# A change to a kernel

A Trainium2 kernel in raw Bass. Each change is traced through the code before it is run; then its result is given, and at the end why.

## The inputs

From the reference program:

~~~python
kernel_name = 'mk_adaln_ffn_d2_seqx_r2_0e5e32'
~~~

The reference program's inputs, by name, type and shape:

~~~text
x: float32 [32, 128, 1024]
itok_B_1_198: int32 [32]
itok_B_0_6: int32 [32]
L0_cond_weights: float32 [200, 128, 128]
L0_ffn_gate_w: float32 [64, 1024]
L0_ffn_wg: float32 [64, 1024, 384]
L0_ffn_wu: float32 [64, 1024, 384]
L0_ffn_wd: float32 [64, 384, 1024]
L1_cond_W: float32 [1024, 1024]
L1_cond_A: float32 [8, 16, 1024]
L1_cond_Bm: float32 [8, 1024, 16]
L1_cond_scalings: float32 [8]
L1_ffn_base_w: float32 [1024, 1024]
L1_ffn_base_b: float32 [1024]
L1_ffn_router_w: float32 [8, 1024]
L1_ffn_router_b: float32 [8]
L1_ffn_lora_A: float32 [8, 1024, 16]
L1_ffn_lora_B: float32 [8, 16, 1024]
~~~

## The kernel

This version passes the check below. Parts that the changes do not touch are left out, as marked.

~~~python
from contextlib import ExitStack
import concourse.bass as bass
from concourse import mybir
F32 = mybir.dt.float32
F32R = mybir.dt.float32r
BF16 = mybir.dt.bfloat16
I32 = mybir.dt.int32
ALU = mybir.AluOpType
ACT = mybir.ActivationFunctionType
AX_X = mybir.AxisListType.X
P = 128
NB = 32
D = 1024
E = 64
I = 384
CAP = 256
TOK = NB * P
ROW = D + E
NA = 8
R = 16
NX = D + NA + NA * R
CG = [(0, 384), (384, 768), (768, NX)]
UN = 1536
NRAW = 4
NHL = 8
NY = 4
ZMIN = -87.8
# ... lines 28 to 37 stand in the diff
    out_r = out.rearrange("b c t -> (b c) t")
    w0_r = w0.rearrange("s c d -> (s c) d")
    yd = nc.dram_tensor("yd", (TOK + 2 * P, ROW), F32, kind="Internal").ap()
    acc = nc.dram_tensor("accd", (TOK + 2 * P, D), F32, kind="Internal").ap()
    tab = nc.dram_tensor("tabd", (E * NB + 1, P), F32, kind="Internal").ap()
    tab_v = tab[0:E * NB, :].rearrange("(e i) t -> i e t", i=NB)
    with ExitStack() as ctx:
        def sb(name, shape, dt, stack=None):
            return (stack or ctx).enter_context(nc.sbuf_tensor(name, shape, dt))
        def sem(name):
            return ctx.enter_context(nc.semaphore(name))
        ps = ctx.enter_context(nc.psum_tensor("ps", [P, 8, 512], F32))
        def bank(b, a=0, z=512, p=P):
            return ps[0:p, b, a:z]
        ident = sb("ident", [P, P], F32)
        tri = sb("tri", [P, P], BF16)
        ones = sb("ones", [P, P], BF16)
        slot = sb("slot", [P, 2], F32)
# ... lines 56 to 62 left out
        laR = sb("laR", [P, 8, NA, R], F32)
        bmR = sb("bmR", [P, 8, NA, R], F32)
        moe = ExitStack()
        raw = sb("raw", [P, NRAW, UN], F32, moe)
# ... lines 67 to 79 stand in the diff
        adi = sb("adi", [P, NB], I32, rt)
# ... lines 81 to 96 stand in the diff
        XL = sb("XL", [P, 2, 2, 8, P], F32R, moe)
        sil = sb("sil", [P, 2, I], F32, moe)
# ... lines 99 to 126 stand in the diff
        rb = sb("rb", [P, NA], F32)
        xaH = sb("xaH", [P, 2, 2 * P], F32R)
        xaL = sb("xaL", [P, 2, 2 * P], F32R)
        lg2 = sb("lg2", [P, NA], F32)
# ... lines 131 to 134 left out
        e2 = sb("e2", [P, 2, NA], F32)
        g2 = sb("g2", [P, NA], F32)
        sm2 = sb("sm2", [P, 2], F32)
        gate = sb("gate", [P, NA], F32)
# ... lines 139 to 141 left out
        osb = sb("osb", [P, 3, D], F32)
        d_small, d_bc, d_gw, d_la = sem("d_small"), sem("d_bc"), sem("d_gw"), sem("d_la")
        d_z = sem("d_z")
# ... lines 145 to 156 stand in the diff
        s_f, s_fh, s_fl = sem("s_f"), sem("s_fh"), sem("s_fl")
        s_sl, s_hp, s_out, s_tok, s_wc = sem("s_sl"), sem("s_hp"), sem("s_out"), sem("s_tok"), sem("s_wc")
        d_g = [sem(f"d_g{i}") for i in range(2)]
        d_xg = [sem(f"d_xg{i}") for i in range(2)]
        d_sc = sem("d_sc")
        d_bw = [sem(f"d_bw{i}") for i in range(2)]
        d_wr = [sem(f"d_wr{i}") for i in range(2)]
        s_bf, s_bh, s_bl, s_wh, s_wl = sem("s_bf"), sem("s_bh"), sem("s_bl"), sem("s_wh"), sem("s_wl")
        s_m, s_mh, s_ml = sem("s_m"), sem("s_mh"), sem("s_ml")
        d_ab, d_bi = sem("d_ab"), sem("d_bi")
        d_x1 = [sem(f"d_x1{i}") for i in range(6)]
        d_o = [sem(f"d_o{i}") for i in range(3)]
        s_at, s_ath, s_atl, s_lbh, s_lbl = sem("s_at"), sem("s_ath"), sem("s_atl"), sem("s_lbh"), sem("s_lbl")
        s_xf, s_xh, s_xl = sem("s_xf"), sem("s_xh"), sem("s_xl")
        s_xa, s_xah, s_xal = sem("s_xa"), sem("s_xah"), sem("s_xal")
        s_mm, s_z2, s_e2, s_mg, s_mt, s_mth, s_mtl = [sem(n) for n in ("s_mm", "s_z2", "s_e2", "s_mg", "s_mt", "s_mth", "s_mtl")]
        s_lo, s_fin, s_pb, s_pad = sem("s_lo"), sem("s_fin"), sem("s_pb"), sem("s_pad")
        units, pos = [], {}
# ... lines 175 to 183 left out
        def unit_src(n):
            k, e = units[n]
            h = 0 if k[1] == "A" else UN
# ... lines 187 to 191 left out
        def wait_retired(eng, n):
            k, e = units[n]
            if k[0] == "d":
# ... lines 195 to 200 stand in the diff
        for e in range(E):
            if e + 1 < E:
# ... lines 203 to 207 left out
            return ap1.rearrange("(a n) -> a n", a=1).to_broadcast([P, n])
        block = ctx.enter_context(nc.Block())
# ... lines 210 to 216 stand in the diff
                              scal[a:a + 1].rearrange("(a n) -> a n", a=1).to_broadcast([R, 1])).then_inc(d_bc, 16)
            def load_unit(n):
# ... lines 219 to 232 stand in the diff
                        eng.wait_ge(d_as[i % 4], 16 * (i // 4))
                    eng.dma_start(xt[:, i % 4, :], x_r[i * P:(i + 1) * P, :]).then_inc(d_x[i % 4], 16)
                if i == 3:
# ... lines 236 to 287 stand in the diff
                    eng.dma_start(out_r[(t - 6) * P:(t - 5) * P, :], osb[:, t % 3, :]).then_inc(d_o[t % 3], 16)
                if t < NB:
                    eng.dma_start(x1[:, t % 6, :], acc[t * P:(t + 1) * P, :]).then_inc(d_x1[t % 6], 16)
# ... lines 291 to 293 left out
        def _(eng):
            ch = Count(eng, s_pc)
            eng.memset(ident[:, :], 0.0)
            eng.memset(ones[:, :], 1.0)
            ch.link(eng.memset(tri[:, :], 1.0))
            eng.affine_select(out=ident[:, :], in_=ident[:, :], compare_op=ALU.not_equal, fill=1.0,
                              base=0, pattern=[[-1, P]], channel_multiplier=1)
            eng.affine_select(out=tri[:, :], in_=tri[:, :], compare_op=ALU.is_ge, fill=0.0,
                              base=0, pattern=[[1, P]], channel_multiplier=-1)
            eng.iota(pf[:, :], [[0, 1]], base=0, channel_multiplier=1, allow_small_or_imprecise_dtypes=True)
            eng.iota(slot[:, :], [[P, 2]], base=0, channel_multiplier=1, allow_small_or_imprecise_dtypes=True)
            eng.iota(dum[:, :], [[P, 2]], base=TOK, channel_multiplier=1, allow_small_or_imprecise_dtypes=True)
            eng.iota(e32[:, :, :], [[0, 2], [NB, E]], base=0, channel_multiplier=0,
# ... lines 307 to 324 stand in the diff
                for c in range(2):
                    eng.indirect_dma_start(G[:, e % 2, c, :], None, tab,
                                           bass.IndirectOffsetOnAxis(ap=rowi[:, c * E + e:c * E + e + 1], axis=0))\
                       .then_inc(d_g[e % 2], 16)
            def gather_x(e):
# ... lines 330 to 333 left out
                for c in range(2):
                    eng.indirect_dma_start(Xg[:, e % 2, c, :], None, yd,
                                           bass.IndirectOffsetOnAxis(ap=toki[:, c * E + e:c * E + e + 1], axis=0))\
                       .then_inc(d_xg[e % 2], 16)
            def scatter(e):
                if e >= 1:
                    eng.wait_ge(d_sc, 32 * e)
                for c in range(2):
                    eng.wait_ge(s_out, 4 * e + 2 * c + 2)
# ... lines 343 to 356 left out
            eng.wait_ge(d_sc, 32 * E)
            eng.wait_ge(d_bi, 32)
            for t in range(NB):
                eng.wait_ge(d_x1[t % 6], 16 * (t // 6 + 1))
                eng.wait_ge(s_xf, 2 * (t + 1))
                eng.tensor_tensor(x1[:, t % 6, :], x1[:, t % 6, :], bias[:, :], ALU.add).then_inc(s_pb, 1)
        @block.tensor
        def _(eng):
# ... lines 365 to 371 stand in the diff
                eng.wait_ge(d_x[i % 4], 16 * (i // 4 + 1))
# ... lines 373 to 379 stand in the diff
                for f in range(2):
                    n = 2 * i + f
                    if n >= 2:
                        eng.wait_ge(s_yT, n - 1)
                    for q in range(4):
                        k = 4 * f + q
                        mm = eng.transpose(bank(2 + f, q * P, (q + 1) * P), yrow[:, i % NY, k * P:(k + 1) * P],
                                           ident[:, :])
                    mm.then_inc(s_T, 1)
            def logits(i):
                if i == 0:
# ... lines 391 to 397 stand in the diff
            def counts(i):
                eng.wait_ge(s_mask, 2 * i + 2)
# ... lines 400 to 409 stand in the diff
                    condition(i)
                if 1 <= i <= NB:
# ... lines 412 to 416 left out
            def turn_x(e, j):
                q = fq[("x", e, j)]
                c, h = divmod(j, 2)
                if j == 0:
                    eng.wait_ge(d_xg[e % 2], 32 * (e // 2 + 1))
# ... lines 422 to 428 stand in the diff
                    mm = eng.transpose(bank(6 + q % 2, r * P, (r + 1) * P), Xg[:, e % 2, c, k * P:(k + 1) * P],
                                       ident[:, :])
                mm.then_inc(s_f, 1)
            def turn_h(e, c):
# ... lines 433 to 435 left out
                for j in range(3):
                    mm = eng.transpose(bank(6 + q % 2, j * P, (j + 1) * P), prod[:, c, j, :], ident[:, :])
                mm.then_inc(s_f, 1)
            def up(e):
# ... lines 440 to 442 left out
                for k in range(8):
                    half = "A" if k < 4 else "B"
                    n = pos[("u" + half, e)]
                    if k % 4 == 0:
                        eng.wait_ge(s_L, n + 1)
                    o = (k % 4) * I
                    gs, us = (n - 1) % NHL, n % NHL
                    for c in range(2):
                        ops = [(XH, HR, gs, 0), (XH, HR, us, 1), (XH, LR, gs, 0), (XH, LR, us, 1),
                               (XL, HR, gs, 0), (XL, HR, us, 1)]
                        for m, (X, Wt, s, g) in enumerate(ops):
                            mm = eng.matmul(bank(2 * c + g, 0, I), X[:, e % 2, c, k, :], Wt[:, s, o:o + I],
# ... lines 455 to 459 left out
            def down(e):
                eng.wait_ge(s_fl, fq[("h", e, 1)] + 1)
                eng.wait_ge(s_L, pos[("dB", e)] + 1)
                for c in range(2):
                    for h in range(2):
                        o = 4 * e + 2 * c + h
                        if o >= 2:
                            eng.wait_ge(s_out, o - 1)
                        for j in range(3):
# ... lines 469 to 471 left out
                            for m, (X, Wt) in enumerate([(hH, HR), (hL, HR), (hH, LR)]):
                                mm = eng.matmul(bank(4 + h), X[:, c, j, :], Wt[:, s, f:f + 512],
                                                start=(j == 0 and m == 0), stop=(j == 2 and m == 2))
                        mm.then_inc(s_dn, 1)
            for j in range(4):
                turn_x(0, j)
            for e in range(E):
                up(e)
                if e >= 1:
                    down(e - 1)
# ... lines 482 to 504 stand in the diff
                eng.wait_ge(s_wl, k + 1)
                if k >= 2:
                    eng.wait_ge(s_ml, k - 1)
                b0 = 3 * (k % 2)
                for q in range(8):
                    for m, (X, Y) in enumerate([(WH, BH), (WH, BL), (WL, BH)]):
                        for g, (a, z) in enumerate(CG):
                            mm = eng.matmul(bank(b0 + g, 0, z - a), X[:, k % 2, q, :], Y[:, q, a:z],
                                            start=(q == 0 and m == 0), stop=(q == 7 and m == 2))
                mm.then_inc(s_m, 1)
            eng.wait_ge(d_ab, 32)
            for f in range(2):
                for r in range(4):
                    k = 4 * f + r
                    mm = eng.transpose(bank(6 + f, r * P, (r + 1) * P), ar[:, k * P:(k + 1) * P], ident[:, :])
                mm.then_inc(s_at, 1)
            def turn_t(t, f):
# ... lines 522 to 528 left out
                for r in range(4):
                    k = 4 * f + r
                    mm = eng.transpose(bank(6, r * P, (r + 1) * P), x1[:, t % 6, k * P:(k + 1) * P], ident[:, :])
# ... lines 532 to 561 left out
            for t in range(NB):
# ... lines 563 to 570 left out
                for k in range(9):
# ... lines 572 to 577 left out
                    for m, (X, Y) in enumerate(ops):
                        for n, (a, z) in enumerate(CG):
                            mm = eng.matmul(bank(b0 + n, 0, z - a), X, Y[:, k, a:z],
                                            start=(k == 0 and m == 0), stop=(k == 8 and m == 2))
                    if k == 8:
                        mm.then_inc(s_mm, 1)
# ... lines 584 to 594 left out
        def _(eng):
            def evac_y(i):
                if i >= NY:
                    eng.wait_ge(d_ys[i % NY], 16 * (i // NY))
# ... lines 599 to 625 stand in the diff
                if n >= NHL:
                    wait_retired(eng, n - NHL)
                eng.activation(HR[:, n % NHL, :], raw[:, n % NRAW, :], ACT.Copy).then_inc(s_H, 1)
            def high_x(e, j):
# ... lines 630 to 632 left out
                eng.activation(XH[:, e % 2, c, 4 * h:4 * h + 4, :], bank(6 + q % 2), ACT.Copy).then_inc(s_fh, 1)
            def high_h(e, c):
                q = fq[("h", e, c)]
                eng.wait_ge(s_f, q + 1)
                eng.activation(hH[:, c, :, :], bank(6 + q % 2, 0, I), ACT.Copy).then_inc(s_fh, 1)
# ... lines 638 to 653 left out
            for e in range(E + 1):
# ... lines 655 to 674 left out
                    split("dB", e)
                if e >= 1:
# ... lines 677 to 684 stand in the diff
                eng.wait_ge(s_bf, n + 1)
                if n == 0:
                    eng.activation(BH[:, :, D:D + NA], bank(6, 0, 64).rearrange("p (q a) -> p q a", q=8), ACT.Copy)\
                       .then_inc(s_bh, 1)
# ... lines 689 to 704 stand in the diff
                eng.activation(MH[:, k, 0:768].rearrange("p (g n) -> p g n", g=2), ps[:, b0:b0 + 2, 0:384], ACT.Copy)
                eng.activation(MH[:, k, 768:NX], bank(b0 + 2, 0, NX - 768), ACT.Copy).then_inc(s_mh, 1)
            high_w(0)
            high_w(1)
            for k in range(9):
                high_m(k)
# ... lines 711 to 717 stand in the diff
            def high_t(t, f):
                eng.wait_ge(s_xf, 2 * t + f + 1)
                g, o = t // 2, (t % 2) * P
                eng.activation(xTH[:, g % 2, 4 * f:4 * f + 4, o:o + P], bank(6).rearrange("p (k n) -> p k n", k=4),
                               ACT.Copy).then_inc(s_xh, 1)
            def high_a(g):
                eng.wait_ge(s_xa, g + 1)
                for o in range(2):
                    b = 2 * g + o
                    eng.activation(xaH[:, g % 2, o * P:(o + 1) * P], bank(7, o * P, (o + 1) * P), ACT.Copy,
                                   scale=mk[:, b:b + 1]).then_inc(s_xah, 1)
            def exp2(t):
# ... lines 730 to 732 left out
                eng.activation(e2[:, t % 2, :], z2[:, 0:NA], ACT.Exp).then_inc(s_e2, 1)
# ... lines 734 to 756 left out
        def _(eng):
            ch = Count(eng, s_dv)
# ... lines 759 to 765 stand in the diff
            eng.wait_ge(s_gt, 1)
            eng.tensor_copy(gT[:, :, 0:E], bank(4).rearrange("p (k e) -> p k e", k=8)).then_inc(s_gte, 1)
            eng.wait_ge(d_bc, 16 * 9)
            ch.link(eng.tensor_scalar(mkt[:, 0, :], adi[:, :], -float(R), pf[:, 0:1], ALU.mult, ALU.add))
            ch.link(eng.tensor_scalar(mkt[:, 1, :], mkt[:, 0, :], 0.0, scp[:, 0:1], ALU.is_ge, ALU.mult))
            eng.scalar_tensor_tensor(mk[:, :], mkt[:, 0, :], R - 0.5, mkt[:, 1, :], ALU.is_le, ALU.mult)
            def evac_t(i, f):
                eng.wait_ge(s_T, 2 * i + f + 1)
# ... lines 774 to 821 stand in the diff
            eng.engine_nop().then_inc(s_idx, 1)
            def split(k, e):
                n = pos[(k, e)]
                eng.wait_ge(s_H, n + 1)
                eng.tensor_tensor(LR[:, n % NHL, :], raw[:, n % NRAW, :], HR[:, n % NHL, :].bitcast(F32),
                                  ALU.subtract).then_inc(s_L, 1)
            def low_x(e, j):
# ... lines 829 to 831 left out
                eng.tensor_tensor(XL[:, e % 2, c, 4 * h:4 * h + 4, :].rearrange("p k n -> p (k n)"),
                                  bank(6 + q % 2),
                                  XH[:, e % 2, c, 4 * h:4 * h + 4, :].rearrange("p k n -> p (k n)").bitcast(F32),
                                  ALU.subtract).then_inc(s_fl, 1)
# ... lines 836 to 871 left out
            for e in range(E + 1):
# ... lines 873 to 887 left out
                if e < E:
                    product(e, 0)
# ... lines 890 to 895 stand in the diff
            for n in range(17):
                eng.wait_ge(s_bh, n + 2)
                if n == 0:
                    ins = eng.tensor_tensor(BL[:, :, D:D + NA], bank(6, 0, 64).rearrange("p (q a) -> p q a", q=8),
                                            BH[:, :, D:D + NA].bitcast(F32), ALU.subtract)
# ... lines 901 to 912 stand in the diff
                eng.wait_ge(s_mh, k + 1)
                b0 = 3 * (k % 2)
                eng.tensor_tensor(ML[:, k, 0:768].rearrange("p (g n) -> p g n", g=2), ps[:, b0:b0 + 2, 0:384],
                                  MH[:, k, 0:768].rearrange("p (g n) -> p g n", g=2).bitcast(F32), ALU.subtract)
                eng.tensor_tensor(ML[:, k, 768:NX], bank(b0 + 2, 0, NX - 768), MH[:, k, 768:NX].bitcast(F32),
                                  ALU.subtract).then_inc(s_ml, 1)
            low_w(0)
            low_w(1)
            for k in range(9):
                low_m(k)
# ... lines 923 to 929 stand in the diff
                eng.tensor_tensor(ATL[:, 4 * f:4 * f + 4, :].rearrange("p k n -> p (k n)"), bank(6 + f),
                                  ATH[:, 4 * f:4 * f + 4, :].rearrange("p k n -> p (k n)").bitcast(F32),
                                  ALU.subtract).then_inc(s_atl, 1)
            def low_t(t, f):
# ... lines 934 to 936 left out
                eng.tensor_tensor(xTL[a], bank(6).rearrange("p (k n) -> p k n", k=4), xTH[a].bitcast(F32),
                                  ALU.subtract).then_inc(s_xl, 1)
            def low_a(g):
                for o in range(2):
# ... lines 941 to 943 left out
                    eng.scalar_tensor_tensor(xaL[a], bank(7, o * P, (o + 1) * P), mk[:, b:b + 1], xaH[a].bitcast(F32),
                                             ALU.mult, ALU.subtract).then_inc(s_xal, 1)
# ... lines 946 to 1021 left out
~~~

## The check

Each version is built for the chip and then run in the instruction-level simulator with its race detector on. The run must end, and the outputs must be finite and agree with the reference within bounds. A version can fail by a data race, a semaphore race, a deadlock, NaN or inf, wrong values, a read of memory that it has not written, or a refusal by the build. The simulator fills memory that was never written with NaN and refuses most reads of bytes that still belong to an earlier tile. The race detector takes semaphore waits and drains, with what follows from them, as order. Queue order serves between TensorE's matmuls and transposes, except in the row-tile case below; on another engine it does not order a compute instruction's write after an earlier compute instruction's read, whatever the distance. It also counts as data races, when nothing orders them, two engines on one PSUM bank and 32-partition quadrant, reads included; two matmuls from different row tiles of one tiling mode into one bank and quadrant; and two Pool instructions in which different Q7 cores both read or both write the same 16 partitions, the cores being counted from each operand's start partition. A wait on an engine's compute instruction covers its earlier compute instructions. Most reads of SBUF or PSUM bytes last written under another tensor's name are refused, padding included.

## Change 1, to the kernel above

~~~diff
--- before.py
+++ after.py
@@ -28,10 +28,12 @@
 class Count:
     def __init__(self, eng, sem):
         self.eng, self.sem, self.n = eng, sem, 0
-    def link(self, ins):
+    def mark(self, ins):
         self.n += 1
         ins.then_inc(self.sem, 1)
-        self.eng.wait_ge(self.sem, self.n)
+        return self.n
+    def link(self, ins):
+        self.eng.wait_ge(self.sem, self.mark(ins))
 def adaln_ffn_kernel(nc, x, cond, adap, w0, gate_w, wg, wu, wd, W, A, Bm, scal,
                      base_w, base_b, router_w, router_b, lora_A, lora_B, out):
     x_r = x.rearrange("b c t -> (b c) t")
@@ -67,13 +69,15 @@
         HR = sb("HR", [P, NHL, UN], F32R, moe)
         LR = sb("LR", [P, NHL, UN], F32R, moe)
         rt = ExitStack()
-        wall = sb("wall", [P, NB, P], F32, rt)
+        wall = sb("wall", [P, 16, P], F32, rt)
         xt = sb("xt", [P, 4, D], F32, rt)
-        yrow = sb("yrow", [P, NY, ROW], F32, rt)
+        yrow = sb("yrow", [P, NY, D], F32, rt)
+        wy = sb("wy", [P, NB, E], F32, rt)
         yT = sb("yT", [P, 2, 8, P], F32, rt)
         gT = sb("gT", [P, 8, P], F32, rt)
-        gw = sb("gw", [E, D], F32, rt)
-        zrow = sb("zrow", [P, ROW], F32, rt)
+        gw = raw[0:E, 0, 0:D]
+        ZW = ROW // 4
+        zrow = sb("zrow", [P, ZW], F32, rt)
         e32 = sb("e32", [P, 2, E], F32, rt)
         tacc = sb("tacc", [P, 2, E], F32, rt)
         condi = sb("condi", [P, NB], I32, rt)
@@ -81,16 +85,19 @@
         cidx = sb("cidx", [P, NB], I32, rt)
         scp = sb("scp", [P, 1], F32, rt)
         mkt = sb("mkt", [P, 3, NB], F32, rt)
-        m8 = sb("m8", [P, 2, 8], F32, rt)
-        zz = sb("zz", [P, 2, E], F32, rt)
-        zr = sb("zr", [P, 2, E], F32, rt)
-        eb = sb("eb", [P, 2, E], F32, rt)
-        wm = sb("wm", [P, 2, E], F32, rt)
-        sm = sb("sm", [P, 2, 2], F32, rt)
-        mask = sb("mask", [P, 2, E], BF16, rt)
-        macc = sb("macc", [P, 3, E], BF16, rt)
-        ct = sb("ct", [E, 2, P], F32, rt)
-        cb = sb("cb", [P, 2, E], F32, rt)
+        lgs = sb("lgs", [P, 4, E], F32, rt)
+        m8 = sb("m8", [P, 4, 8], F32, rt)
+        z8 = sb("z8", [P, 4, 8], F32, rt)
+        zz = sb("zz", [P, 4, E], F32, rt)
+        zr = sb("zr", [P, 4, E], F32, rt)
+        eb = sb("eb", [P, 4, E], F32, rt)
+        wm = sb("wm", [P, 4, E], F32, rt)
+        sm = sb("sm", [P, 4], F32, rt)
+        rc = sb("rc", [P, 4], F32, rt)
+        mask = sb("mask", [P, 4, E], BF16, rt)
+        macc = sb("macc", [P, 4, E], BF16, rt)
+        ct = sb("ct", [E, 4, P], F32, rt)
+        cb = sb("cb", [P, 4, E], F32, rt)
         rt.close()
         Xg = sb("Xg", [P, 2, 2, ROW], F32, moe)
         XH = sb("XH", [P, 2, 2, 8, P], F32R, moe)
@@ -99,28 +106,27 @@
         prod = sb("prod", [P, 2, 3, P], F32, moe)
         hH = sb("hH", [P, 2, 3, P], F32R, moe)
         hL = sb("hL", [P, 2, 3, P], F32R, moe)
-        ot = sb("ot", [P, 2, D], F32, moe)
         G = sb("G", [P, 2, 2, P], F32, moe)
         Gj = sb("Gj", [P, P], F32, moe)
         cnt = sb("cnt", [P, 2], F32, moe)
+        ot = sb("ot", [P, 2, D], F32, moe)
         moe.close()
+        x1 = sb("x1", [P, 6, D], F32)
         MH = sb("MH", [P, 9, NX], F32R)
         ML = sb("ML", [P, 9, NX], F32R)
         pre = ExitStack()
+        WH = sb("WH", [P, 2, 8, P], F32R, pre)
+        WL = sb("WL", [P, 2, 8, P], F32R, pre)
         BH = sb("BH", [P, 8, NX], F32R, pre)
         BL = sb("BL", [P, 8, NX], F32R, pre)
-        bw = sb("bw", [P, 2, D], F32, pre)
-        wr = sb("wr", [P, 2, 8, P], F32, pre)
-        WH = sb("WH", [P, 2, 8, P], F32R, pre)
-        WL = sb("WL", [P, 2, 8, P], F32R, pre)
         pre.close()
-        x1 = sb("x1", [P, 6, D], F32)
+        ar, lb = x1[:, 4, :], x1[:, 5, :]
+        def wr(k):
+            return x1[:, 2 + k % 2, :].rearrange("p (q d) -> p q d", q=8)
         xTH = sb("xTH", [P, 2, 8, 2 * P], F32R)
         xTL = sb("xTL", [P, 2, 8, 2 * P], F32R)
-        ar = sb("ar", [P, D], F32)
         ATH = sb("ATH", [P, 8, P], F32R)
         ATL = sb("ATL", [P, 8, P], F32R)
-        lb = sb("lb", [P, D], F32)
         lbH = sb("lbH", [P, D], F32R)
         lbL = sb("lbL", [P, D], F32R)
         bias = sb("bias", [P, D], F32)
@@ -145,12 +151,14 @@
         d_x = [sem(f"d_x{i}") for i in range(4)]
         d_as = [sem(f"d_as{i}") for i in range(4)]
         d_ys = [sem(f"d_ys{i}") for i in range(NY)]
-        d_ts = [sem(f"d_ts{i}") for i in range(2)]
+        d_ts = [sem(f"d_ts{i}") for i in range(4)]
+        d_wy = sem("d_wy")
+        s_lgc = sem("s_lgc")
         d_w = [sem(f"d_w{i}") for i in range(4)]
         s_pc, s_cst, s_cidx, s_dv, s_zr = sem("s_pc"), sem("s_cst"), sem("s_cidx"), sem("s_dv"), sem("s_zr")
         s_gt, s_gte = sem("s_gt"), sem("s_gte")
         s_Y, s_yr, s_T, s_yT, s_lg = sem("s_Y"), sem("s_yr"), sem("s_T"), sem("s_yT"), sem("s_lg")
-        s_z, s_e, s_rt, s_wy, s_mask, s_cum = sem("s_z"), sem("s_e"), sem("s_rt"), sem("s_wy"), sem("s_mask"), sem("s_cum")
+        s_z, s_e, s_wy, s_mask, s_cum = sem("s_z"), sem("s_e"), sem("s_wy"), sem("s_mask"), sem("s_cum")
         s_cte, s_cb, s_idx = sem("s_cte"), sem("s_cb"), sem("s_idx")
         d_raw = [sem(f"d_raw{i}") for i in range(NRAW)]
         s_H, s_L, s_k, s_dn = sem("s_H"), sem("s_L"), sem("s_k"), sem("s_dn")
@@ -195,6 +203,7 @@
                 eng.wait_ge(s_dn, 4 * (e + 1))
             else:
                 eng.wait_ge(s_k, 2 * e + (1 if k[1] == "A" else 2))
+        BF = [6, 7, 0, 1, 2, 3, 4, 5]
         fq = {}
         for j in range(4):
             fq[("x", 0, j)] = len(fq)
@@ -210,7 +219,7 @@
         @block.sync
         def _(eng):
             eng.dma_start(condi[:, :], bcast(cond, NB)).then_inc(d_small, 16)
-            eng.dma_start(gw[:, :], gate_w).then_inc(d_gw, 16)
+            eng.dma_start(gw, gate_w).then_inc(d_gw, 16)
             eng.dma_start(adi[:, :], bcast(adap, NB)).then_inc(d_bc, 16)
             for a in range(NA):
                 eng.dma_start(scp[R * a:R * a + R, :],
@@ -219,14 +228,7 @@
                 if n >= NRAW:
                     eng.wait_ge(s_L, n - NRAW + 1)
                 eng.dma_start(raw[:, n % NRAW, :], unit_src(n)).then_inc(d_raw[n % NRAW], 16)
-            def store_y(i):
-                eng.wait_ge(s_yr, 2 * i + 2)
-                eng.wait_ge(s_wy, i + 1)
-                eng.dma_start(yd[i * P:(i + 1) * P, :], yrow[:, i % NY, :]).then_inc(d_ys[i % NY], 16)
-            def store_t(i):
-                eng.wait_ge(s_cte, i + 1)
-                eng.dma_start(tab_v[i], ct[:, i % 2, :]).then_inc(d_ts[i % 2], 16)
-            for i in range(NB + 4):
+            for i in range(NB + 1):
                 if i < NB:
                     if i >= 4:
                         eng.wait_ge(s_Y, 2 * (i - 3))
@@ -236,52 +238,55 @@
                     eng.wait_ge(s_zr, 1)
                     for c in range(2):
                         r0 = TOK + c * P
-                        eng.dma_start(yd[r0:r0 + P, :], zrow[:, :]).then_inc(d_z, 16)
-                        eng.dma_start(acc[r0:r0 + P, :], zrow[:, 0:D]).then_inc(d_z, 16)
+                        for q in range(4):
+                            eng.dma_start(yd[r0:r0 + P, q * ZW:(q + 1) * ZW], zrow[:, :]).then_inc(d_z, 16)
+                            eng.dma_start(acc[r0:r0 + P, q * 256:(q + 1) * 256], zrow[:, 0:256]).then_inc(d_z, 16)
                     eng.dma_start(tab[E * NB:E * NB + 1, :], zrow[0:1, 0:P]).then_inc(d_z, 16)
-                if 1 <= i <= NB:
+                if i >= 1:
                     j = i - 1
                     eng.wait_ge(d_x[j % 4], 16 * (j // 4 + 1))
                     eng.dma_start(acc[j * P:(j + 1) * P, :], xt[:, j % 4, :]).then_inc(d_as[j % 4], 16)
-                if i >= 3 and i - 3 < NB:
-                    store_y(i - 3)
-                if i >= 4:
-                    store_t(i - 4)
-                if i == 22:
-                    for n in range(NRAW):
-                        load_unit(n)
-                if i == 12:
-                    for e in range(NA):
-                        with nc.allow_non_contiguous_dma(reason="64-byte rows"):
-                            eng.dma_start(laR[:, :, e, :],
-                                          lora_A[e].rearrange("(q p) r -> p q r", p=P)).then_inc(d_la, 16)
-                            eng.dma_start(bmR[:, :, e, :],
-                                          Bm[e].rearrange("(q p) r -> p q r", p=P)).then_inc(d_la, 16)
+                if i >= 24 and i % 2 == 0 and i < 24 + 2 * NRAW:
+                    load_unit((i - 24) // 2)
+                if 4 <= i < 4 + NA:
+                    e = i - 4
+                    with nc.allow_non_contiguous_dma(reason="64-byte rows"):
+                        eng.dma_start(laR[:, :, e, :],
+                                      lora_A[e].rearrange("(q p) r -> p q r", p=P)).then_inc(d_la, 16)
+                        eng.dma_start(bmR[:, :, e, :],
+                                      Bm[e].rearrange("(q p) r -> p q r", p=P)).then_inc(d_la, 16)
             for n in range(NRAW, len(units)):
                 load_unit(n)
-            eng.wait_ge(s_dn, 4 * E)
-            eng.wait_ge(s_out, 4 * E)
-            eng.wait_ge(d_sc, 32 * E)
-            eng.dma_start(bw[0:NA, 0, :], router_w).then_inc(d_bw[0], 16)
-            for k in range(2):
-                eng.dma_start(wr[:, k, :, :], W.rearrange("(q p) d -> p q d", p=P)[:, :, k * P:(k + 1) * P])\
-                   .then_inc(d_wr[k], 16)
-            for j in range(8):
-                s = (j + 1) % 2
-                if j >= 1:
-                    eng.wait_ge(s_bf, 1 + 2 * (j - 1))
-                eng.dma_start(bw[:, s, :], base_w[j * P:(j + 1) * P, :]).then_inc(d_bw[s], 16)
+            eng.wait_ge(s_L, len(units))
+            eng.dma_start(x1[0:NA, 0, :], router_w).then_inc(d_bw[0], 16)
+            eng.dma_start(x1[:, 1, :], base_w[0:P, :]).then_inc(d_bw[1], 16)
+            def load_w(k):
+                eng.dma_start(wr(k), W.rearrange("(q p) d -> p q d", p=P)[:, :, k * P:(k + 1) * P])\
+                   .then_inc(d_wr[k % 2], 16)
+            load_w(0)
+            load_w(1)
+            for j in range(1, 8):
+                eng.wait_ge(s_bf, 1 + 2 * (j - 1))
+                eng.dma_start(x1[:, (j + 1) % 2, :], base_w[j * P:(j + 1) * P, :]).then_inc(d_bw[(j + 1) % 2], 16)
+            eng.dma_start(ar, A.rearrange("a r d -> (a r) d")).then_inc(d_ab, 16)
+            eng.dma_start(lb, lora_B.rearrange("e r d -> (e r) d")).then_inc(d_ab, 16)
             for k in range(2, 8):
                 eng.wait_ge(s_wl, k - 1)
-                eng.dma_start(wr[:, k % 2, :, :], W.rearrange("(q p) d -> p q d", p=P)[:, :, k * P:(k + 1) * P])\
-                   .then_inc(d_wr[k % 2], 16)
+                load_w(k)
+            def load_x(t):
+                eng.dma_start(x1[:, t % 6, :], acc[t * P:(t + 1) * P, :]).then_inc(d_x1[t % 6], 16)
+            eng.wait_ge(d_sc, 32 * E)
+            eng.wait_ge(s_bf, 17)
+            load_x(0)
+            load_x(1)
+            eng.wait_ge(s_wl, 8)
+            load_x(2)
+            load_x(3)
             eng.wait_ge(s_m, 9)
-            eng.dma_start(ar[:, :], A.rearrange("a r d -> (a r) d")).then_inc(d_ab, 16)
-            for t in range(4):
-                eng.dma_start(x1[:, t, :], acc[t * P:(t + 1) * P, :]).then_inc(d_x1[t], 16)
             eng.dma_start(bias[:, :], bcast(base_b, D)).then_inc(d_bi, 16)
             eng.dma_start(rb[:, :], bcast(router_b, NA)).then_inc(d_bi, 16)
-            eng.dma_start(lb[:, :], lora_B.rearrange("e r d -> (e r) d")).then_inc(d_ab, 16)
+            eng.wait_ge(s_at, 2)
+            eng.wait_ge(s_lbl, 1)
             for t in range(4, NB + 6):
                 if t >= 6:
                     eng.wait_ge(s_fin, 2 * (t - 5))
@@ -307,18 +312,21 @@
                      allow_small_or_imprecise_dtypes=True).then_inc(s_cst, 1)
             eng.wait_ge(s_cidx, 1)
             for b in range(NB):
-                eng.indirect_dma_start(wall[:, b, :], None, w0_r,
+                if b >= 16:
+                    eng.wait_ge(s_Y, 2 * (b - 15))
+                eng.indirect_dma_start(wall[:, b % 16, :], None, w0_r,
                                        bass.IndirectOffsetOnAxis(ap=cidx[:, b:b + 1], axis=0))\
                    .then_inc(d_w[b // 8], 16)
             def gather_tab(e):
                 if e == 0:
-                    for s in range(2):
-                        eng.wait_ge(d_ts[s], 16 * (NB // 2))
+                    for s in range(4):
+                        eng.wait_ge(d_ts[s], 16 * (NB // 4))
+                    eng.wait_ge(d_wy, 16 * NB // 4)
                     for s in range(NY):
                         eng.wait_ge(d_ys[s], 16 * len(range(s, NB, NY)))
                     for s in range(4):
                         eng.wait_ge(d_as[s], 16 * (NB // 4))
-                    eng.wait_ge(d_z, 80)
+                    eng.wait_ge(d_z, 16 * 17)
                     eng.wait_ge(s_idx, 1)
                 if e >= 2:
                     eng.wait_ge(s_tok, 2 * (e - 1))
@@ -365,7 +373,7 @@
             eng.wait_ge(s_cst, 1)
             eng.wait_ge(d_gw, 16)
             for k in range(8):
-                mm = eng.transpose(bank(4, k * E, (k + 1) * E), gw[:, k:D:8], ident[0:E, 0:E])
+                mm = eng.transpose(bank(4, k * E, (k + 1) * E), raw[0:E, 0, k:D:8], ident[0:E, 0:E])
             mm.then_inc(s_gt, 1)
             def condition(i):
                 eng.wait_ge(d_w[i // 8], 16 * 8)
@@ -373,7 +381,7 @@
                 for h in range(2):
                     if i:
                         eng.wait_ge(s_yr, 2 * i - 1 + h)
-                    eng.matmul(bank(h), wall[:, i, :], xt[:, i % 4, h * 512:(h + 1) * 512],
+                    eng.matmul(bank(h), wall[:, i % 16, :], xt[:, i % 4, h * 512:(h + 1) * 512],
                                start=True, stop=True).then_inc(s_Y, 1)
             def turn(i):
                 eng.wait_ge(s_yr, 2 * i + 2)
@@ -391,7 +399,7 @@
                     eng.wait_ge(s_gte, 1)
                 eng.wait_ge(s_yT, 2 * i + 2)
                 if i >= 2:
-                    eng.wait_ge(s_rt, i - 1)
+                    eng.wait_ge(s_lgc, i - 1)
                 for k in range(8):
                     mm = eng.matmul(bank(4 + i % 2, 0, P), yT[:, i % 2, k, :], gT[:, k, :], start=(k == 0), stop=(k == 7))
                 mm.then_inc(s_lg, 1)
@@ -400,10 +408,10 @@
                 if i >= 2:
                     eng.wait_ge(s_cte, i - 1)
                 b = 6 + i % 2
-                eng.matmul(bank(b, 0, P, E), mask[:, i % 2, :], tri[:, :], start=True, stop=(i == 0))
+                eng.matmul(bank(b, 0, P, E), mask[:, i % 4, :], tri[:, :], start=True, stop=(i == 0))
                 if i:
-                    eng.matmul(bank(b, 0, P, E), macc[:, (i - 1) % 3, :], ones[:, :], start=False, stop=True)
-                eng.matmul(bank(b, P, P + E), ones[:, :], macc[:, i % 3, :], start=True, stop=True)\
+                    eng.matmul(bank(b, 0, P, E), macc[:, (i - 1) % 4, :], ones[:, :], start=False, stop=True)
+                eng.matmul(bank(b, P, P + E), ones[:, :], macc[:, i % 4, :], start=True, stop=True)\
                    .then_inc(s_cum, 1)
             for i in range(NB + 4):
                 if i < NB:
@@ -422,7 +430,6 @@
                 if q >= 2:
                     eng.wait_ge(s_fl, q - 1)
                 else:
-                    eng.wait_ge(s_rt, NB)
                     eng.wait_ge(s_cte, NB)
                 for r in range(4):
                     k = 4 * h + r
@@ -482,23 +489,26 @@
                 for c in range(2):
                     turn_h(e, c)
             down(E - 1)
-            eng.wait_ge(s_out, 4 * E)
             eng.wait_ge(s_hp, 2 * E)
             eng.wait_ge(s_fl, len(fq))
             eng.wait_ge(d_bw[0], 16)
             for q in range(8):
-                mm = eng.transpose(bank(6, q * NA, (q + 1) * NA), bw[0:NA, 0, q * P:(q + 1) * P], ident[0:NA, 0:NA])
+                mm = eng.transpose(bank(BF[0], q * NA, (q + 1) * NA), x1[0:NA, 0, q * P:(q + 1) * P],
+                                   ident[0:NA, 0:NA])
             mm.then_inc(s_bf, 1)
             for j in range(8):
                 s = (j + 1) % 2
                 eng.wait_ge(d_bw[s], 16 * (1 + (j + 1) // 2 if s == 0 else j // 2 + 1))
                 for f in range(2):
                     n = 1 + 2 * j + f
-                    if n >= 2:
-                        eng.wait_ge(s_bl, n)
+                    if n == 6:
+                        eng.wait_ge(s_out, 4 * E)
+                    if n >= 8:
+                        eng.wait_ge(s_bl, n - 6)
                     for r in range(4):
                         q = 4 * f + r
-                        mm = eng.transpose(bank(6 + n % 2, r * P, (r + 1) * P), bw[:, s, q * P:(q + 1) * P], ident[:, :])
+                        mm = eng.transpose(bank(BF[n % 8], r * P, (r + 1) * P), x1[:, s, q * P:(q + 1) * P],
+                                           ident[:, :])
                     mm.then_inc(s_bf, 1)
             eng.wait_ge(s_bl, 18)
             for k in range(9):
@@ -599,27 +609,49 @@
                     eng.wait_ge(s_T, 2 * (i - NY) + 2)
                 for h in range(2):
                     eng.wait_ge(s_Y, 2 * i + h + 1)
-                    eng.activation(yrow[:, i % NY, 0:D].rearrange("q (k p) -> q p k", k=8)[:, 64 * h:64 * h + 64, :],
+                    eng.activation(yrow[:, i % NY, :].rearrange("q (k p) -> q p k", k=8)[:, 64 * h:64 * h + 64, :],
                                    bank(h).rearrange("q (p k) -> q p k", k=8), ACT.Copy).then_inc(s_yr, 1)
+            def store_y(i):
+                eng.wait_ge(s_yr, 2 * i + 2)
+                eng.dma_start(yd[i * P:(i + 1) * P, 0:D], yrow[:, i % NY, :]).then_inc(d_ys[i % NY], 16)
+            def copy_l(i):
+                eng.wait_ge(s_lg, i + 1)
+                if i >= 4:
+                    eng.wait_ge(s_z, i - 3)
+                eng.activation(lgs[:, i % 4, :], bank(4 + i % 2, 0, E), ACT.Copy).then_inc(s_lgc, 1)
             def exps(i):
                 eng.wait_ge(s_z, i + 1)
-                if i >= 2:
-                    eng.wait_ge(s_wy, i - 1)
-                eng.activation(eb[:, i % 2, :], zz[:, i % 2, :], ACT.Exp).then_inc(s_e, 1)
-            def evac_c(i):
+                eng.activation(eb[:, i % 4, :], zz[:, i % 4, :], ACT.Exp).then_inc(s_e, 1)
+            def copy_c(i):
                 eng.wait_ge(s_cum, i + 1)
-                if i >= 2:
-                    eng.wait_ge(d_ts[i % 2], 16 * (i // 2))
-                    eng.wait_ge(s_cb, i - 1)
-                eng.activation(ct[:, i % 2, :], bank(6 + i % 2, 0, P, E), ACT.Copy)
-                eng.activation(cb[:, i % 2, :], bank(6 + i % 2, P, P + E), ACT.Copy).then_inc(s_cte, 1)
-            for i in range(NB + 4):
+                if i >= 4:
+                    eng.wait_ge(d_ts[i % 4], 16 * (i // 4))
+                    eng.wait_ge(s_cb, i - 3)
+                eng.activation(ct[:, i % 4, :], bank(6 + i % 2, 0, P, E), ACT.Copy)
+                eng.activation(cb[:, i % 4, :], bank(6 + i % 2, P, P + E), ACT.Copy).then_inc(s_cte, 1)
+            def store_c(i):
+                eng.wait_ge(s_cte, i + 1)
+                eng.dma_start(tab_v[i], ct[:, i % 4, :]).then_inc(d_ts[i % 4], 16)
+            def store_w(i):
+                eng.wait_ge(s_wy, i + 1)
+                a = i - 3
+                eng.dma_start(yd[a * P:(i + 1) * P, D:ROW].rearrange("(b q) e -> q b e", q=P),
+                              wy[:, a:i + 1, :]).then_inc(d_wy, 16)
+            for i in range(NB + 8):
+                if 3 <= i < NB + 3:
+                    copy_l(i - 3)
+                if 4 <= i < NB + 4:
+                    exps(i - 4)
+                if 5 <= i < NB + 5:
+                    copy_c(i - 5)
                 if i < NB:
                     evac_y(i)
-                if 3 <= i <= NB + 2:
-                    exps(i - 3)
-                if i >= 4:
-                    evac_c(i - 4)
+                if 1 <= i <= NB:
+                    store_y(i - 1)
+                if 6 <= i < NB + 6:
+                    store_c(i - 6)
+                if i >= 8 and (i - 7) % 4 == 0:
+                    store_w(i - 8)
             def split(k, e):
                 n = pos[(k, e)]
                 eng.wait_ge(d_raw[n % NRAW], 16 * (n // NRAW + 1))
@@ -677,8 +709,16 @@
                     result(e - 1, 1, 0)
                     result(e - 1, 1, 1)
             eng.wait_ge(s_dn, 4 * E)
-            eng.wait_ge(d_sc, 32 * E)
             eng.wait_ge(d_la, 16 * 16)
+            def high_w(k):
+                if k < 8:
+                    eng.wait_ge(d_wr[k % 2], 16 * (k // 2 + 1))
+                    src = wr(k)
+                else:
+                    src = bmR[:, :, :, :].rearrange("p q a r -> p q (a r)")
+                if k >= 2:
+                    eng.wait_ge(s_m, k - 1)
+                eng.activation(WH[:, k % 2, :, :], src, ACT.Copy).then_inc(s_wh, 1)
             eng.activation(BH[:, :, D + NA:NX], laR[:, :, :, :].rearrange("p q a r -> p q (a r)"), ACT.Copy)\
                .then_inc(s_bh, 1)
             for n in range(17):
@@ -689,16 +729,7 @@
                 else:
                     j, f = divmod(n - 1, 2)
                     eng.activation(BH[:, 4 * f:4 * f + 4, j * P:(j + 1) * P],
-                                   bank(6 + n % 2).rearrange("p (q n) -> p q n", q=4), ACT.Copy).then_inc(s_bh, 1)
-            def high_w(k):
-                if k < 8:
-                    eng.wait_ge(d_wr[k % 2], 16 * (k // 2 + 1))
-                    src = wr[:, k % 2, :, :]
-                else:
-                    src = bmR[:, :, :, :].rearrange("p q a r -> p q (a r)")
-                if k >= 2:
-                    eng.wait_ge(s_m, k - 1)
-                eng.activation(WH[:, k % 2, :, :], src, ACT.Copy).then_inc(s_wh, 1)
+                                   bank(BF[n % 8]).rearrange("p (q n) -> p q n", q=4), ACT.Copy).then_inc(s_bh, 1)
             def high_m(k):
                 eng.wait_ge(s_m, k + 1)
                 b0 = 3 * (k % 2)
@@ -711,7 +742,7 @@
                 if k + 2 < 9:
                     high_w(k + 2)
             eng.wait_ge(d_ab, 32)
-            eng.activation(lbH[:, :], lb[:, :], ACT.Copy).then_inc(s_lbh, 1)
+            eng.activation(lbH[:, :], lb, ACT.Copy).then_inc(s_lbh, 1)
             for f in range(2):
                 eng.wait_ge(s_at, f + 1)
                 eng.activation(ATH[:, 4 * f:4 * f + 4, :], bank(6 + f), ACT.Copy).then_inc(s_ath, 1)
@@ -759,7 +790,7 @@
             eng.memset(zrow[:, :], 0.0).then_inc(s_zr, 1)
             eng.memset(gT[:, :, :], 0.0)
             eng.memset(tacc[:, :, :], 0.0)
-            ch.link(eng.memset(sm[:, :, :], 0.0))
+            eng.memset(sm[:, :], 0.0)
             eng.wait_ge(d_small, 16)
             eng.wait_ge(s_cst, 1)
             eng.tensor_scalar(cidx[:, :], condi[:, :], float(P), pf[:, 0:1], ALU.mult, ALU.add).then_inc(s_cidx, 1)
@@ -774,48 +805,76 @@
                 if i >= 2:
                     eng.wait_ge(s_lg, i - 1)
                 eng.tensor_copy(yT[:, i % 2, 4 * f:4 * f + 4, :], bank(2 + f)).then_inc(s_yT, 1)
-            def route(i):
-                b = i % 2
-                lg = bank(4 + b, 0, E)
-                eng.wait_ge(s_lg, i + 1)
-                ch.link(eng.max(m8[:, 0, :], lg))
-                eng.tensor_scalar(m8[:, 1, :], m8[:, 0, :], m8[:, 0, 0:1], ZMIN, ALU.subtract, ALU.max)
-                eng.tensor_scalar(zz[:, b, :], lg, m8[:, 0, 0:1], ZMIN, ALU.subtract, ALU.max).then_inc(s_z, 1)
-                ch.link(eng.tensor_copy(sm[:, 1, 0:1], m8[:, 0, 0:1]))
-                ch.link(eng.match_replace(zr[:, b, :], m8[:, 1, :], zz[:, b, :], 1.0))
-                if i >= 2:
-                    eng.wait_ge(s_cum, i - 1)
+            seen = {}
+            def top(i):
+                eng.wait_ge(s_lgc, i + 1)
+                seen["m", i] = ch.mark(eng.max(m8[:, i % 4, :], lgs[:, i % 4, :]))
+            def shift(i):
+                eng.wait_ge(s_dv, seen["m", i])
+                b = i % 4
+                eng.tensor_scalar(z8[:, b, :], m8[:, b, :], m8[:, b, 0:1], ZMIN, ALU.subtract, ALU.max)
+                eng.tensor_scalar(zz[:, b, :], lgs[:, b, :], m8[:, b, 0:1], ZMIN, ALU.subtract, ALU.max)\
+                   .then_inc(s_z, 1)
+            def choose(i):
+                eng.wait_ge(s_z, i + 1)
+                b = i % 4
+                seen["r", i] = ch.mark(eng.match_replace(zr[:, b, :], z8[:, b, :], zz[:, b, :], 1.0))
+            def marks(i):
+                eng.wait_ge(s_dv, seen["r", i])
+                b = i % 4
+                if i >= 4:
+                    eng.wait_ge(s_cum, i - 2)
                 eng.tensor_scalar(mask[:, b, :], zr[:, b, :], 0.5, None, ALU.is_ge).then_inc(s_mask, 1)
                 if i:
-                    eng.scalar_tensor_tensor(macc[:, i % 3, :], zr[:, b, :], 0.5, macc[:, (i - 1) % 3, :],
+                    eng.wait_ge(s_mask, 2 * i)
+                    eng.scalar_tensor_tensor(macc[:, b, :], zr[:, b, :], 0.5, macc[:, (i - 1) % 4, :],
                                              ALU.is_ge, ALU.add).then_inc(s_mask, 1)
                 else:
-                    eng.tensor_scalar(macc[:, 0, :], zr[:, b, :], 0.5, None, ALU.is_ge).then_inc(s_mask, 1)
+                    eng.tensor_scalar(macc[:, 0, :], zr[:, 0, :], 0.5, None, ALU.is_ge).then_inc(s_mask, 1)
             def weigh(i):
-                b = i % 2
+                b = i % 4
                 eng.wait_ge(s_e, i + 1)
-                ch.link(eng.scalar_tensor_tensor(wm[:, b, :], zr[:, b, :], 0.5, eb[:, b, :], ALU.is_ge, ALU.mult,
-                                                 accum_out=sm[:, 0, 0:1]))
-                ch.link(eng.reciprocal(sm[:, 0, 1:2], sm[:, 0, 0:1]))
-                eng.tensor_scalar(yrow[:, i % NY, D:ROW], wm[:, b, :], sm[:, 0, 1:2], None, ALU.mult).then_inc(s_wy, 1)
+                seen["w", i] = ch.mark(eng.scalar_tensor_tensor(
+                    wm[:, b, :], zr[:, b, :], 0.5, eb[:, b, :], ALU.is_ge, ALU.mult, accum_out=sm[:, b:b + 1]))
+            def invert(i):
+                eng.wait_ge(s_dv, seen["w", i])
+                b = i % 4
+                seen["c", i] = ch.mark(eng.reciprocal(rc[:, b:b + 1], sm[:, b:b + 1]))
+            def share(i):
+                eng.wait_ge(s_dv, seen["c", i])
+                b = i % 4
+                eng.tensor_scalar(wy[:, i, :], wm[:, b, :], rc[:, b:b + 1], None, ALU.mult).then_inc(s_wy, 1)
             def tiles(i):
                 eng.wait_ge(s_cte, i + 1)
-                eng.scalar_tensor_tensor(tacc[:, 0, :], cb[:, i % 2, :], slot[:, 0:1], tacc[:, 0, :],
+                if i:
+                    eng.wait_ge(s_cb, i)
+                eng.scalar_tensor_tensor(tacc[:, 0, :], cb[:, i % 4, :], slot[:, 0:1], tacc[:, 0, :],
                                          ALU.is_le, ALU.add)
-                ch.link(eng.scalar_tensor_tensor(tacc[:, 1, :], cb[:, i % 2, :], slot[:, 1:2], tacc[:, 1, :],
-                                                 ALU.is_le, ALU.add))
-                eng.engine_nop().then_inc(s_cb, 1)
-            for i in range(NB + 4):
+                eng.scalar_tensor_tensor(tacc[:, 1, :], cb[:, i % 4, :], slot[:, 1:2], tacc[:, 1, :],
+                                         ALU.is_le, ALU.add).then_inc(s_cb, 1)
+            for i in range(NB + 8):
+                a = i - 3
+                if 0 <= a < NB:
+                    top(a)
                 if 1 <= i <= NB:
                     evac_t(i - 1, 0)
+                if 0 <= a < NB:
+                    shift(a)
+                if 0 <= i - 6 < NB:
+                    tiles(i - 6)
+                if 0 <= a - 1 < NB:
+                    weigh(a - 1)
+                if 0 <= a < NB:
+                    choose(a)
+                if 0 <= a - 1 < NB:
+                    invert(a - 1)
+                if 1 <= i <= NB:
                     evac_t(i - 1, 1)
-                if 2 <= i <= NB + 1:
-                    route(i - 2)
-                    eng.engine_nop().then_inc(s_rt, 1)
-                if 3 <= i <= NB + 2:
-                    weigh(i - 3)
-                if i >= 4:
-                    tiles(i - 4)
+                if 0 <= a < NB:
+                    marks(a)
+                if 0 <= a - 1 < NB:
+                    share(a - 1)
+            eng.wait_ge(s_cb, NB)
             eng.tensor_scalar(t128[:, :, :], tacc[:, :, :], float(P), None, ALU.mult)
             ch.link(eng.tensor_tensor(rowi[:, :].rearrange("p (c e) -> p c e", c=2), tacc[:, :, :], e32[:, :, :],
                                       ALU.add))
@@ -890,6 +949,7 @@
                     product(e, 1)
                     split("dA", e)
                     split("dB", e)
+            eng.wait_ge(d_sc, 32 * E)
             eng.wait_ge(s_bh, 1)
             eng.tensor_tensor(BL[:, :, D + NA:NX], laR[:, :, :, :].rearrange("p q a r -> p q (a r)"),
                               BH[:, :, D + NA:NX].bitcast(F32), ALU.subtract).then_inc(s_bl, 1)
@@ -901,12 +961,12 @@
                 else:
                     j, f = divmod(n - 1, 2)
                     a = (slice(None), slice(4 * f, 4 * f + 4), slice(j * P, (j + 1) * P))
-                    ins = eng.tensor_tensor(BL[a], bank(6 + n % 2).rearrange("p (q n) -> p q n", q=4),
+                    ins = eng.tensor_tensor(BL[a], bank(BF[n % 8]).rearrange("p (q n) -> p q n", q=4),
                                             BH[a].bitcast(F32), ALU.subtract)
                 ins.then_inc(s_bl, 1)
             def low_w(k):
                 eng.wait_ge(s_wh, k + 1)
-                src = wr[:, k % 2, :, :] if k < 8 else bmR[:, :, :, :].rearrange("p q a r -> p q (a r)")
+                src = wr(k) if k < 8 else bmR[:, :, :, :].rearrange("p q a r -> p q (a r)")
                 eng.tensor_tensor(WL[:, k % 2, :, :], src, WH[:, k % 2, :, :].bitcast(F32), ALU.subtract)\
                    .then_inc(s_wl, 1)
             def low_m(k):
@@ -923,7 +983,7 @@
                 if k + 2 < 9:
                     low_w(k + 2)
             eng.wait_ge(s_lbh, 1)
-            eng.tensor_tensor(lbL[:, :], lb[:, :], lbH[:, :].bitcast(F32), ALU.subtract).then_inc(s_lbl, 1)
+            eng.tensor_tensor(lbL[:, :], lb, lbH[:, :].bitcast(F32), ALU.subtract).then_inc(s_lbl, 1)
             eng.memset(z2[:, 8:14], 1e30).then_inc(s_pad, 1)
             for f in range(2):
                 eng.wait_ge(s_ath, f + 1)
~~~

### Trace

1. Hunks in order.
- `Count` gains `mark`, and `link` uses it.
- rt buffers: `wall` 16 slots, `yrow` D wide, new `wy`, `gw` in `raw[0:E,0]`, `zrow` 272 wide, routing buffers in four slots.
- moe moves `ot` last. `x1` is now first after it; WH/WL precede BH/BL; `ar`, `lb`, `wr` and the base_w staging live in `x1`.
- Semaphores: `d_ts` x4, `d_wy`, `s_lgc`; `s_rt` gone. `BF` is a bank list.
- Sync: y/tab stores leave, `load_unit` is spread, and the phase 3 loads wait `s_L`, `s_bf`, `s_wl`, `s_at`, `s_lbl`.
- Pool: `wall` ring wait and new totals.
- PE: wall/macc slots, `s_lgc`, later `s_out` wait, BF banks.
- ACT: copies logits, issues stores, loses a `d_sc` wait.
- DVE: staged routing, `ch.link` on the `sm` memset dropped, `d_sc` wait added.

2. `mark` returns n after `then_inc`, and `link` waits for that n. Only DVE raises `s_dv`, so marks and links share one ordered count. Closed.

3. Space. `wall` -8192, `yrow` -1024, `wy` +8192, `gw` -4096, `zrow` -3264; the four-slot buffers add about 5.3 KiB. The rt stack falls from about 77.0 to 73.9 thousand bytes above the 122880 of raw/HR/LR. The final layout peaks at 24576 + 83520 + 16384 + 74240 = 198720, below the former peak of about 199900. No space fault.

4. `gw` in raw slot 0. Sync's `load_unit(0)` runs at i=24, after `eng.wait_ge(s_Y, 2 * (i - 3))` = 42. Those matmuls follow the gate transposes on PE, and a wait covers earlier ones. The transposes wait `d_gw`. Units 0..3 come at i=24, 26, 28, 30, filling slots 0..3 in order.

5. Wall ring. b=16 waits `s_Y` 2 (condition 0 done); b=23 waits 16 (condition 7). Condition 16 needs `d_w[2]` = 128, hence only b≤23. b=31 waits 32 (condition 15). No cycle.

6. zrow: 4·272 = 1088 = ROW. The DMAs are 2·4·2+1 = 17, matching `16 * 17`. laR/bmR: i=4..11 gives 16 DMAs, matching `16 * 16`.

7. Routing slots, DVE iteration i with a=i-3. `top(4)` rewrites m8 slot 0, last read by `shift(0)`; `marks(3)` waited on `seen["r",3]`, a later DVE instruction, so that read is covered. `shift(4)` rewrites zz/z8 slot 0: `choose(0)` is covered likewise, and `exps(0)` by `s_e` in `weigh(0)`. `choose(4)` rewrites zr slot 0: `weigh(0)` is covered by `invert(0)`'s wait. `exps(4)` follows `s_z` 5, long after `weigh(0)`. `copy_l(4)` waits `s_z` 1, which covers top and shift 0.

8. Mask and macc. `marks(4)` waits `s_cum` 2, which is counts 0 and 1. mask slot 0 was read by counts 0 and macc slot 0 by counts 0 and 1. The DVE read of macc slot 0 by `marks(1)` is covered by `s_mask` waits. macc reads the predecessor after `s_mask` 2i. `counts(31)` uses slots 3 and 2. Closed.

9. Weights and sum. `share` reads rc after `seen["c"]` and wm after `seen["w"]`. The `sm` memset and first `accum_out` are separated by the mkt links. `tiles(i)` waits `s_cb` i, so both tacc halves are ordered; `copy_c(4)` waits `s_cb` 1 and `d_ts[0]` 16, so ct/cb slot 0 is free.

10. Deadlock among the three engines? ACT i=10: `copy_l(7)` needs logits 7, whose evac_t(7) is DVE iteration 8; `exps(6)` needs shift 6 at DVE iteration 9; `copy_c(5)` needs marks 5 at DVE iteration 8. DVE 9 needs `copy_l(6)`, `exps(5)` from ACT 9 and `copy_c(3)` from ACT 8. All point backwards. PE's logits/counts call lines are left out, but the waits inside them name earlier copies. `store_w` runs at i=11,15,..,39 for tiles 3,7,..,31: eight stores, 128 = `16 * NB // 4`. Each takes `wy[:, a:i+1]` after `s_wy` i+1.

11. Dropped `s_rt` in `turn_x`. The path is `d_xg`, Pool gather, `s_idx`, DVE, which had waited every `s_lgc`; banks 4/5 are clean. Banks 6/7 have `s_cte` NB. All DMA sources in rt are covered by `d_wy`, `d_ts`, `d_ys`, `d_as`, `d_z`.

12. x1 lies exactly on raw (24576 bytes). Sync waits `s_L` = len(units), after the last ACT and DVE reads of raw. base_w slot for j waits `s_bf` 2j-1, the transposes of j-2. j=1 has `d_bw[0]` 32, matching PE's 1+(2)//2. `wr` slots 2/3 are reloaded after `s_wl` k-1; `load_x(2)` waits `s_wl` 8; slots 4/5 wait `s_at` 2 and `s_lbl` 1.

13. BH over Xg, with ACT no longer waiting `d_sc`. Could the last results still read an Xg gate column? The result body is left out, so take that possibility. `s_dn` 4E implies `s_out` 254, so only expert 63's c=1 results remain; that column is at moe byte 17400. BH starts at 1600 with 4640-byte rows, so this is row 3, column 470: j=3, f=0, n=7. ACT's n=7 waits `s_bf` 8, after PE's `s_out` wait at n=6. Earlier BH writes miss it. BL covers sil, prod, G and ot, behind DVE's `d_sc` wait.

14. BF banks. n=2..5 use 0..3 after `s_hp` 2E; n=6,7 use 4,5 after `s_out`; n≥8 waits `s_bl` n-6, exactly tile n-8 plus the laR increment. Matmuls wait `s_bl` 18. WH sits in LR, whose PE reads end before `s_dn` 4E. Later lbH, ATH and bias over BH follow `s_m` 9.

15. The dropped link. `eng.memset(gT[:, :, :], 0.0)` is followed by tacc memset, sm memset, the cidx `tensor_scalar`, then `tensor_copy(gT[:, :, 0:E], ...)`. Is that overwrite ordered? `s_gt` comes from PE, which waited only Pool and a DMA, so no semaphore links it. This is write after write on one engine, not write after an earlier read; three DVE operations stand between. The Trainium skill calls ScalarE/VectorE queues strict FIFO and says a next DVE operation that is not held can start early, with one intervening operation removing a measured stale read. It does not speak of two writes. The values stay right; a report by the detector remains possible. Later readers of tacc and sm have the mkt links.

16. Weighing: counts, slots and overlays close. The one remaining exposure is the gT memset/copy pair, separated by three DVE operations on an in-order queue. The riskiest new access otherwise is BH over Xg, if the last results still read a gate column there as step 13 assumes; that case is closed by `if n == 6: eng.wait_ge(s_out, 4 * E)`. The forecast is a pass, with a data race as the alternative.

Verdict before the run: it passes the check (chance of passing: 69 in 100).

### Result

The version failed with a data race.

~~~text
RaceCondition: Single-core race (core 0)
WRITE(gT) without proper synchronization with prior op WRITE(gT) which is DVE instruction #2, but this WRITE is only synchronized with DVE instructions through #0.
Prior Instruction I-24150 : DVE Memset out=[dt.float32@gT_set:[[1024, 128], [1, 1024]]] mode=Const constant=0 
Current Instruction I-24157 : DVE TensorCopy wait:S[s_gt]>=1 out=[dt.float32@gT_set:[[1024, 128], [128, 8], [1, 64]]] in=[dt.float32@ps_set+2048:[[4096, 128], [1, 512]]]  update:S[s_gte]++1
~~~

## Trying a fix

Step 15 found it: the message pairs the `gT` memset, DVE instruction #2, with the `tensor_copy` that waits `s_gt` and knows DVE only through #0. Waiting on the `sm` memset again covers #2; at that line one wait also covers the `zrow` and `tacc` memsets.

~~~diff
--- before.py
+++ after.py
@@ -791,5 +791,5 @@
             eng.memset(gT[:, :, :], 0.0)
             eng.memset(tacc[:, :, :], 0.0)
-            eng.memset(sm[:, :], 0.0)
+            ch.link(eng.memset(sm[:, :], 0.0))
             eng.wait_ge(d_small, 16)
             eng.wait_ge(s_cst, 1)
~~~

The wait on `s_dv` follows the `gT` memset and precedes the copy, so the two writes become ordered. `link` and `mark` share one counter, so every later number in `seen` moves by the same increment, and no buffer or space total changes. The remaining risk is a second fault that this early stop hid, in the four-slot routing or in the phase 3 overlays; those orders recount as closed, so a pass is likelier. Chance of passing: 79 in 100.

The patched version passed the check.

The run confirms that the restored wait orders the `gT` pair and that no second fault follows; the patched version was not run on a chip. The patch cures the fault and gives up one dropped link of the change: DVE waits for its memsets before the `cidx` operation. A `mark` on the `sm` memset, with its wait just before the `gT` copy, would let `cidx` go ahead; no run tested that.

## Why change 1 failed

The deciding rule is in the check: order between DVE compute instructions' writes to the same bytes comes from waits and drains, with what follows from them, not from queue order. Before the change, the link on the `sm` memset supplied that wait.

Harm on a chip is unclear. The Trainium skill's page "VectorE: DVE Perf Modes" reports that a semaphore or one intervening DVE operation removed a measured stale read; that measurement does not settle two writes.

The trace in hindsight. Step 15 found the exact pair and saw that no semaphore links it; step 16 then accepted it because of "three DVE operations on an in-order queue". That used FIFO issue and a measurement of reads to excuse a write after write, against the stated check. Step 15's "The values stay right" was not shown either: the run stopped at the race. The patched version's pass bears out the other orders for this check.

Smaller corrections: the four-slot buffers in step 3 grow by 5200 bytes, about 5.1 KiB, not 5.3. In step 13, if the assumed gate column is D + 63 of the last slot, its byte is 17404 and the BH column 471, not 17400 and 470; n=7 still follows.

To carry over. When a change drops a self-wait on an engine other than TensorE, list every access that the wait covered, not only its own operand, and find order from other waits or a drain before each later access of that engine to the same bytes, unless both only read; on Pool, also order the pairs of different Q7 cores on the same 16 partitions that the check names. Intervening operations on that engine do not satisfy this checker.
